# A change to a kernel

A Trainium2 kernel in Tile for eight cores. Each change is traced through the code before it is run; then its result is given, and at the end why.

## The inputs

From the reference program:

~~~python
kernel_name = 'mk_seq_postln_d1_jaxref_r8_9aef4d'
~~~

The reference program's inputs, by name, type and shape, before any split over the cores:

~~~text
L0_attn_x: bfloat16 [2, 2048, 128]
L0_attn_Wq: bfloat16 [128, 512]
L0_attn_Wk: bfloat16 [128, 512]
L0_attn_Wv: bfloat16 [128, 128]
L0_attn_Wb: bfloat16 [128, 4]
L0_attn_Wg: bfloat16 [128, 128]
L0_attn_Wo: bfloat16 [128, 128]
L0_attn_norm_w: bfloat16 [32]
L0_ffn_gate_w: bfloat16 [8, 128]
L0_ffn_w1: bfloat16 [8, 128, 448]
L0_ffn_w2: bfloat16 [8, 448, 128]
L0_ffn_w3: bfloat16 [8, 128, 448]
~~~

## The kernel

This version passes the check below.

~~~python
import numpy as np
import ml_dtypes
import concourse.bass as bass
from concourse import mybir
BF = mybir.dt.bfloat16
F32 = mybir.dt.float32
U32 = mybir.dt.uint32
U16 = mybir.dt.uint16
I32 = mybir.dt.int32
ACT = mybir.ActivationFunctionType
ALU = mybir.AluOpType
AX = mybir.AxisListType
NOSYNC = mybir.DependencyInfo(mybir.DependencyClass.NoSync, mybir.DependencyReason.DATA)
HEADS = ("core_b", "hbm")
N_EXP, F_DIM, CAP = 8, 448, 640.0
LEVELS = (2, 4, 8, 16, 32, 64)
def input_shard_spec():
    return {
        "L0_attn_Wq": (None, HEADS),
        "L0_attn_Wk": (None, HEADS),
        "L0_attn_Wv": (None, HEADS),
        "L0_attn_Wb": (None, HEADS),
        "L0_attn_Wg": (None, HEADS),
    }
def _bf(a):
    return np.ascontiguousarray(a, dtype=np.float32).astype(ml_dtypes.bfloat16)
def _tables():
    i = np.arange(128)
    row, col = i[:, None], i[None, :]
    up_incl = (row <= col).astype(np.float32)
    low1 = ((row == col + 1) & (col % 2 == 0))[:, 0::2]
    up1 = ((row == col - 1) & (col % 2 == 1))[:, 1::2]
    parts = {"up_incl": up_incl, "low1": low1, "up1": up1}
    for n in LEVELS:
        off = (row // n == col // n - 1) & ((col // n) % 2 == 1)
        parts["lv%d" % n] = off.reshape(128, 64 // n, 2, n)[:, :, 1, :].reshape(128, 64)
    parts["t16"] = (row // 16 == col // 16) & (row <= col)
    parts["ones16"] = row // 16 == np.arange(8)[None, :]
    offs, at = {}, 0
    for nm, p in parts.items():
        offs[nm] = (at, at + p.shape[1])
        at += p.shape[1]
    tab = np.concatenate([np.asarray(p, np.float32) for p in parts.values()], axis=1)
    k = np.arange(64)
    kr, kc, mc = k[:, None] // 8, k[:, None] % 8, col // 16
    less = np.stack([(kc < mc) | ((kc == mc) & (kr < r)) for r in range(8)])
    return tab, offs, less
def kernel(tc, ins, outs):
    nc = tc.nc
    x, out = ins["L0_attn_x"], outs[0]
    grp = [list(range(8))]
    pid = nc.sync.partition_id()
    bidx = nc.s_assert_within(pid >> 2, 0, 1)
    tab, coff, less = _tables()
    cdram = nc.inline_tensor(_bf(tab), name="consts_tbl")
    ldram = nc.inline_tensor(_bf(less), name="less_tbl")
    with (
        tc.sbuf_pool(name="per", bufs=1) as per,
        tc.sbuf_pool(name="wrk", bufs=2) as wrk,
        tc.sbuf_pool(name="ffn", bufs=3) as ffn,
    ):
        from contextlib import ExitStack
        pa = ExitStack()
        pF = pa.enter_context(tc.psum_pool(name="pF", bufs=3))
        pP1 = pa.enter_context(tc.psum_pool(name="pP1", bufs=1))
        pQ = pa.enter_context(tc.psum_pool(name="pQ", bufs=2))
        pS = pa.enter_context(tc.psum_pool(name="pS", bufs=1))
        warm = per.tile([128, 2], F32, name="warm")
        nc.vector.memset(warm[:], 0.0)
        nc.scalar.activation(warm[:, 0:1], warm[:, 1:2], ACT.Silu)
        wsrc = per.tile([128, 512], BF, name="wsrc")
        nc.vector.memset(wsrc[:], 0.0)
        wps = pQ.tile([128, 512], F32, name="wps", tag="Q")
        for i in range(9):
            nc.tensor.matmul(wps[:], lhsT=wsrc[:, 0:128], rhs=wsrc[:], start=True, stop=True)
        ident = per.tile([128, 128], BF, name="ident")
        nc.gpsimd.memset(ident[:], 0.0)
        nc.gpsimd.affine_select(ident[:], ident[:], pattern=[[-1, 128]], base=0, channel_multiplier=1, compare_op=ALU.not_equal, fill=1.0)
        xn = per.tile([128, 16, 128], BF, name="xn")
        wqk = per.tile([128, 2, 128], BF, name="wqk")
        wvgb = per.tile([128, 65], BF, name="wvgb")
        con = per.tile([128, tab.shape[1]], BF, name="con")
        nw16 = per.tile([128, 32], BF, name="nw16")
        nc.scalar.dma_start(out=wqk[:, 0, :], in_=ins["L0_attn_Wk"][:, :])
        nc.scalar.dma_start(out=con[:], in_=cdram[:, :])
        nc.gpsimd.dma_start(out=wvgb[:, 0:32], in_=ins["L0_attn_Wv"][:, :])
        nc.gpsimd.dma_start(out=wvgb[:, 32:64], in_=ins["L0_attn_Wg"][:, :])
        nc.gpsimd.dma_start(out=wvgb[:, 64:65], in_=ins["L0_attn_Wb"][:, :])
        nc.gpsimd.dma_start(out=nw16[:], in_=ins["L0_attn_norm_w"][:].unsqueeze(0).to_broadcast([128, 32]))
        for g in range(4):
            nc.sync.dma_start(
                out=xn[:, g * 4:(g + 1) * 4, :],
                in_=x[bass.ds(bidx, 1), g * 512:(g + 1) * 512, :].rearrange("o (c p) f -> p (o c) f", p=128),
            )
            if g == 0:
                nc.sync.dma_start(out=wqk[:, 1, :], in_=ins["L0_attn_Wq"][:, :])
        wo = per.tile([128, 128], BF, name="wo")
        nc.sync.dma_start(out=wo[:], in_=ins["L0_attn_Wo"][:, :])
        gw = per.tile([8, 128], BF, name="gw")
        nc.sync.dma_start(out=gw[:], in_=ins["L0_ffn_gate_w"][:, :])
        xr = per.tile([128, 2, 2, 128], BF, name="xr")
        for h in range(2):
            for b in range(2):
                nc.sync.dma_start(
                    out=xr[:, h, b, :],
                    in_=x[b].rearrange("(h c r t) f -> h r c t f", h=2, c=8, r=8)[h, bass.ds(pid, 1)].rearrange("o c t f -> (o c) t f"),
                )
        sless = per.tile([64, 128], BF, name="sless")
        nc.sync.dma_start(out=sless[:], in_=ldram[bass.ds(pid, 1)].rearrange("o k m -> (o k) m"))
        w1 = per.tile([128, 8, F_DIM], BF, name="w1")
        w3 = per.tile([128, 8, F_DIM], BF, name="w3")
        w2 = per.tile([128, 4, 8, 128], BF, name="w2")
        nc.gpsimd.memset(w2[64:128, :, 3, :], 0.0)
        nc.gpsimd.memset(w2[0:64, :, 4, :], 0.0)
        w2d = ins["L0_ffn_w2"]
        for p in range(4):
            nc.sync.dma_start(out=w1[:, 2 * p:2 * p + 2, :], in_=ins["L0_ffn_w1"][2 * p:2 * p + 2].rearrange("e m f -> m e f"))
            nc.sync.dma_start(out=w3[:, 2 * p:2 * p + 2, :], in_=ins["L0_ffn_w3"][2 * p:2 * p + 2].rearrange("e m f -> m e f"))
            nc.sync.dma_start(out=w2[:, p, 0:3, :], in_=w2d[2 * p, 0:384].rearrange("(j q) m -> q j m", q=128))
            nc.sync.dma_start(out=w2[0:64, p, 3, :], in_=w2d[2 * p, 384:448])
            nc.sync.dma_start(out=w2[64:128, p, 4, :], in_=w2d[2 * p + 1, 0:64])
            nc.sync.dma_start(out=w2[:, p, 5:8, :], in_=w2d[2 * p + 1, 64:448].rearrange("(j q) m -> q j m", q=128))
        w1f = w1[:].rearrange("m e f -> m (e f)")
        w3f = w3[:].rearrange("m e f -> m (e f)")
        def cst(nm):
            a, b = coff[nm]
            return con[:, a:b]
        TU, lvb = [], []
        for g in range(4):
            TU.append(per.tile([128, 2, 512], BF, name="TU%d" % g))
        for s in range(2):
            lvb.append(per.tile([128, 6, 512], BF, name="lvb%d" % s))
        def preset(ap, n, eng):
            eng.tensor_copy(ap.rearrange("p l (c f) -> p (l c) f", f=128), ident[:].unsqueeze(1).to_broadcast([128, n, 128]))
        preset(TU[0][:], 8, nc.vector)
        preset(TU[1][:], 8, nc.vector)
        preset(lvb[0][:], 24, nc.vector)
        preset(lvb[1][:], 24, nc.vector)
        nhalf = per.tile([128, 4], F32, name="nhalf")
        nc.gpsimd.memset(nhalf[:], -0.5)
        ones1 = per.tile([128, 1], BF, name="ones1")
        nc.gpsimd.memset(ones1[:], 1.0)
        nwb = per.tile([128, 32], F32, name="nwb")
        nc.gpsimd.tensor_copy(nwb[:], nw16[:])
        S_ps = pS.tile([128, 32], F32, name="S_ps")
        uO = pS.tile([128, 3, 4, 32], F32, name="uO")
        st = {"S": None, "prev": None}
        G = [dict() for _ in range(4)]
        def front(g):
            d = G[g]
            tp = pF.tile([128, 512], BF, name="tp", tag="F")
            for c in range(4):
                nc.tensor.transpose(tp[:, c * 128:(c + 1) * 128], xn[:, g * 4 + c, :], ident[:])
            xT = wrk.tile([128, 512], BF, name="xT")
            nc.vector.tensor_copy(xT[:], tp[:])
            pkT = pF.tile([128, 512], F32, name="pkT", tag="F")
            nc.tensor.matmul(pkT[:], lhsT=wqk[:, 0, :], rhs=xT[:], start=True, stop=True)
            pv = pF.tile([128, 280], F32, name="pv", tag="F")
            pv4 = pv[:, 0:260].rearrange("p (c f) -> p c f", c=4)
            for c in range(4):
                nc.tensor.matmul(pv4[:, c, :], lhsT=xT[:, c * 128:(c + 1) * 128], rhs=wvgb[:], start=True, stop=True)
            sq = wrk.tile([128, 512], BF, name="sq")
            nc.scalar.activation(sq[:], pkT[:], ACT.Square)
            kT = wrk.tile([128, 512], BF, name="kT")
            nc.scalar.copy(kT[:], pkT[:])
            for c in range(4):
                nc.tensor.matmul(pv[:, 264 + c:265 + c], lhsT=sq[:, c * 128:(c + 1) * 128], rhs=ones1[:], start=True, stop=True)
            bt = wrk.tile([128, 4], F32, name="bt")
            nc.scalar.activation(bt[:], pv4[:, :, 64], ACT.Tanh, scale=0.5)
            w = wrk.tile([128, 4], F32, name="w")
            nc.vector.tensor_scalar(w[:], pv[:, 264:268], 1e-12, None, ALU.add)
            nc.vector.tensor_scalar(bt[:], bt[:], 0.5, 0.5, ALU.mult, ALU.add)
            rec = wrk.tile([128, 4], F32, name="rec")
            nc.vector.reciprocal(rec[:], w[:])
            nd = wrk.tile([128, 4], F32, name="nd")
            nc.vector.scalar_tensor_tensor(nd[:], bt[:], -1.0, rec[:], ALU.mult, ALU.mult)
            pG = pF.tile([128, 4, 128], F32, name="pG", tag="F")
            for c in range(4):
                sl = slice(c * 128, (c + 1) * 128)
                nc.tensor.matmul(pG[:, c, :], lhsT=kT[:, sl], rhs=kT[:, sl], start=True, stop=True)
            Mi = wrk.tile([128, 512], BF, name="Mi", bufs=3)
            nc.vector.tensor_tensor(Mi[:].rearrange("p (c f) -> p c f", c=4), pG[:], nd[:].unsqueeze(2).to_broadcast([128, 4, 128]), ALU.mult)
            d["T"], d["U"] = TU[g][:, 0, :], TU[g][:, 1, :]
            l1 = pF.tile([128, 2, 4, 64], F32, name="l1", tag="F")
            for c in range(4):
                Mc = Mi[:, c * 128:(c + 1) * 128]
                nc.tensor.matmul(l1[:, 1, c, :], lhsT=Mc, rhs=ident[:].rearrange("p (k w) -> p k w", w=2)[:, :, 1], start=True, stop=True)
            for c in range(4):
                Mc = Mi[:, c * 128:(c + 1) * 128]
                nc.tensor.matmul(l1[:, 0, c, :], lhsT=ident[:], rhs=Mc.rearrange("p (k w) -> p k w", w=2)[:, :, 0], start=True, stop=True)
            nc.vector.copy_predicated(
                d["U"].rearrange("p (c k w) -> p c k w", c=4, w=2)[:, :, :, 1],
                cst("up1").bitcast(U16).unsqueeze(1).to_broadcast([128, 4, 64]), l1[:, 1])
            nc.vector.copy_predicated(
                d["T"].rearrange("p (c k w) -> p c k w", c=4, w=2)[:, :, :, 0],
                cst("low1").bitcast(U16).unsqueeze(1).to_broadcast([128, 4, 64]), l1[:, 0])
            d.update(kT=kT, Mi=Mi, xT=xT, pv4=pv4, bt=bt, w=w, nd=nd)
        def front2(g):
            d = G[g]
            kT, xT, pv4, bt, w, nd = (d[k] for k in ("kT", "xT", "pv4", "bt", "w", "nd"))
            y = wrk.tile([128, 4], F32, name="y")
            nc.gpsimd.tensor_tensor(y[:], w[:], nhalf[:], ALU.pow)
            nc.gpsimd.tensor_tensor(y[:], y[:], bt[:], ALU.mult)
            vt = per.tile([128, 4, 32], BF, name="vt%d" % g)
            nc.vector.tensor_tensor(vt[:], pv4[:, :, 0:32], y[:].unsqueeze(2).to_broadcast([128, 4, 32]), ALU.mult)
            sg = wrk.tile([128, 4, 32], F32, name="sg")
            nc.scalar.activation(sg[:], pv4[:, :, 32:64], ACT.Silu)
            pq = pF.tile([128, 512], F32, name="pq", tag="F")
            nc.tensor.matmul(pq[:], lhsT=wqk[:, 1, :], rhs=xT[:], start=True, stop=True)
            qT = per.tile([128, 512], BF, name="qT%d" % g)
            nc.scalar.activation(qT[:], pq[:], ACT.Copy, scale=float(128 ** -0.5))
            pk = pF.tile([128, 4, 128], F32, name="pk", tag="F")
            for c in range(4):
                nc.tensor.matmul(pk[:, c, :], lhsT=xT[:, c * 128:(c + 1) * 128], rhs=wqk[:, 0, :], start=True, stop=True)
            kt = per.tile([128, 4, 128], BF, name="kt%d" % g)
            nc.scalar.copy(kt[:], pk[:])
            kd = per.tile([128, 4, 128], BF, name="kd%d" % g)
            nc.gpsimd.tensor_tensor(kd[:], kt[:], nd[:].unsqueeze(2).to_broadcast([128, 4, 128]), ALU.mult)
            pP = pF.tile([128, 4, 128], F32, name="pP", tag="F")
            for c in range(4):
                sl = slice(c * 128, (c + 1) * 128)
                nc.tensor.matmul(pP[:, c, :], lhsT=kT[:, sl], rhs=qT[:, sl], start=True, stop=True)
            PT = per.tile([128, 4, 128], BF, name="PT%d" % g)
            nc.vector.tensor_tensor(PT[:], pP[:], cst("up_incl").unsqueeze(1).to_broadcast([128, 4, 128]), ALU.mult)
            px = pF.tile([128, 2, 2, 128], F32, name="px", tag="F")
            for q in range(2):
                ca, cb = slice(q * 256, q * 256 + 128), slice(q * 256 + 128, q * 256 + 256)
                nc.tensor.matmul(px[:, 0, q, :], lhsT=kT[:, cb], rhs=kT[:, ca], start=True, stop=True)
                nc.tensor.matmul(px[:, 1, q, :], lhsT=kT[:, ca], rhs=qT[:, cb], start=True, stop=True)
            Mx = per.tile([128, 2, 128], BF, name="Mx%d" % g)
            nc.vector.tensor_tensor(Mx[:], px[:, 0], nd[:].rearrange("p (q w) -> p q w", w=2)[:, :, 1:2].to_broadcast([128, 2, 128]), ALU.mult)
            Px = per.tile([128, 2, 128], BF, name="Px%d" % g)
            nc.scalar.copy(Px[:], px[:, 1])
            gwt = per.tile([128, 4, 32], F32, name="gwt%d" % g)
            nc.gpsimd.tensor_tensor(gwt[:], sg[:], nwb[:].unsqueeze(1).to_broadcast([128, 4, 32]), ALU.mult)
            d.update(kt=kt, kd=kd, vt=vt, qT=qT, PT=PT, gwt=gwt, Mx=Mx, Px=Px)
        def lv_views(g, li):
            d = G[g]
            n = LEVELS[li]
            def ck(ap, w):
                return ap.rearrange("p (c k w n) -> p c k w n", c=4, w=2, n=n)[:, :, :, w, :]
            def fl(ap, w):
                return ap.rearrange("p (k w n) -> p k w n", w=2, n=n)[:, :, w, :]
            return n, d["T"], d["U"], d["Mi"], lvb[g % 2][:, li, :], ck, fl
        def lv_a(g, li):
            n, T, U, Mi, P1, ck, fl = lv_views(g, li)
            p1 = pP1.tile([128, 4, 64], F32, name="p1", tag="P")
            for c in range(4):
                nc.tensor.matmul(p1[:, c, :].rearrange("p (k n) -> p k n", n=n), lhsT=Mi[:, c * 128:(c + 1) * 128], rhs=ck(U, 1)[:, c], start=True, stop=True)
            nc.vector.copy_predicated(
                ck(P1, 1),
                cst("lv%d" % n).bitcast(U16).rearrange("p (k n) -> p k n", n=n).unsqueeze(1).to_broadcast([128, 4, 64 // n, n]),
                p1[:].rearrange("p c (k n) -> p c k n", n=n))
        def lv_b(g, li):
            n, T, U, Mi, P1, ck, fl = lv_views(g, li)
            last = n == 64
            ptu = pQ.tile([128, 2, 256], F32, name="ptu", tag="Q")
            for c in range(4):
                nc.tensor.matmul(ptu[:, 1, c * 64:(c + 1) * 64].rearrange("p (k n) -> p k n", n=n), lhsT=T[:, c * 128:(c + 1) * 128], rhs=ck(P1, 1)[:, c], start=True, stop=True)
            for c in range(0, 4, 2 if last else 1):
                nc.tensor.matmul(ptu[:, 0, c * 64:(c + 1) * 64].rearrange("p (k n) -> p k n", n=n), lhsT=P1[:, c * 128:(c + 1) * 128], rhs=ck(T, 0)[:, c], start=True, stop=True)
            nc.scalar.copy(fl(U, 1), ptu[:, 1, :].rearrange("p (k n) -> p k n", n=n))
            if not last:
                nc.scalar.copy(fl(T, 0), ptu[:, 0, :].rearrange("p (k n) -> p k n", n=n))
            else:
                nc.scalar.copy(T.rearrange("p (c h) -> p c h", h=64)[:, 0::4], ptu[:, 0, :].rearrange("p (c h) -> p c h", h=64)[:, 0::2])
        def invert2(ga, gb):
            lv_a(ga, 0)
            lv_a(gb, 0)
            for li in range(6):
                lv_b(ga, li)
                if li < 5:
                    lv_a(ga, li + 1)
                lv_b(gb, li)
                if li < 5:
                    lv_a(gb, li + 1)
        def wmat(g):
            d = G[g]
            T, U, kd = d["T"], d["U"], d["kd"]
            ux = pQ.tile([128, 2, 2, 128], F32, name="ux", tag="Q")
            for q in range(2):
                nc.tensor.matmul(ux[:, 0, q, :], lhsT=d["Mx"][:, q, :], rhs=U[:, q * 256 + 128:q * 256 + 256], start=True, stop=True)
            p2 = wrk.tile([128, 2, 128], BF, name="p2")
            nc.scalar.copy(p2[:], ux[:, 0])
            for q in range(2):
                nc.tensor.matmul(ux[:, 1, q, :], lhsT=T[:, q * 256:q * 256 + 128], rhs=p2[:, q, :], start=True, stop=True)
            Ux = per.tile([128, 2, 128], BF, name="Ux%d" % g)
            nc.vector.tensor_copy(Ux[:], ux[:, 1])
            pW = pQ.tile([128, 4, 128], F32, name="pW", tag="Q")
            for c in range(4):
                nc.tensor.matmul(pW[:, c, :], lhsT=kd[:, c, :], rhs=U[:, c * 128:(c + 1) * 128], start=True, stop=c % 2 == 0)
                if c % 2:
                    nc.tensor.matmul(pW[:, c, :], lhsT=kd[:, c - 1, :], rhs=Ux[:, c // 2, :], start=False, stop=True)
            nW = per.tile([128, 4, 128], BF, name="nW%d" % g)
            nc.scalar.copy(nW[:], pW[:])
            d.update(nW=nW, Ux=Ux)
        def chain(g):
            d = G[g]
            kt, vt, qT, PT, Px, nW, U, Ux = (d[k] for k in ("kt", "vt", "qT", "PT", "Px", "nW", "U", "Ux"))
            o = 1 + g % 2
            def mm(dst, lhsT, rhs, start=False):
                return nc.tensor.matmul(dst, lhsT=lhsT, rhs=rhs, start=start, stop=True, skip_group_check=True)
            for c in range(4):
                m = mm(uO[:, 0, c, :], U[:, c * 128:(c + 1) * 128], vt[:, c, :], c == 0)
                if c == 0 and st["prev"] is not None:
                    tc.add_manual_dep(m.ins, st["prev"].ins.name, NOSYNC, reason="bank bits")
                if c % 2:
                    mm(uO[:, 0, c, :], Ux[:, c // 2, :], vt[:, c - 1, :])
            for q in range(2):
                a, b = 2 * q, 2 * q + 1
                first, last = g == 0 and q == 0, g == 3 and q == 1
                if not first:
                    for c in (a, b):
                        mm(uO[:, 0, c, :], nW[:, c, :], st["S"][:])
                u = wrk.tile([128, 2, 32], BF, name="u")
                nc.vector.tensor_copy(u[:], uO[:, 0, a:b + 1, :])
                if not last:
                    for c in (a, b):
                        mm(S_ps[:], kt[:, c, :], u[:, c - a, :], first and c == a)
                if not first:
                    for c in (a, b):
                        mm(uO[:, o, c, :], qT[:, c * 128:(c + 1) * 128], st["S"][:])
                mm(uO[:, o, a, :], PT[:, a, :], u[:, 0, :])
                mm(uO[:, o, b, :], Px[:, q, :], u[:, 0, :])
                st["prev"] = mm(uO[:, o, b, :], PT[:, b, :], u[:, 1, :])
                if not last:
                    S = wrk.tile([128, 32], BF, name="S_sb")
                    nc.vector.tensor_copy(S[:], S_ps[:])
                    st["S"] = S
        og = [per.tile([128, 8, 32], BF, name="og%d" % h) for h in range(2)]
        def headnorm(g):
            d = G[g]
            o = 1 + g % 2
            osq = wrk.tile([128, 4, 32], F32, name="osq")
            nc.scalar.activation(osq[:], uO[:, o], ACT.Square)
            oss = wrk.tile([128, 4], F32, name="oss")
            nc.vector.tensor_reduce(oss[:], osq[:], AX.X, ALU.add)
            ors = wrk.tile([128, 4], F32, name="ors")
            nc.vector.tensor_scalar(oss[:], oss[:], 1.0 / 32, 1e-5, ALU.mult, ALU.add)
            nc.gpsimd.tensor_tensor(ors[:], oss[:], nhalf[:], ALU.pow)
            t = wrk.tile([128, 4, 32], F32, name="ogt")
            nc.vector.tensor_tensor(t[:], uO[:, o], d["gwt"][:], ALU.mult)
            nc.vector.tensor_tensor(og[g // 2][:, (g % 2) * 4:(g % 2) * 4 + 4, :], t[:], ors[:].unsqueeze(2).to_broadcast([128, 4, 32]), ALU.mult)
        rec = []
        def a2a(h):
            rg = per.tile([128, 8, 32], BF, name="rg%d" % h)
            with tc.collective(replica_groups=grp, shared_outs=[rg[:]], sems=1) as cc:
                (s,) = cc.sems
                inc = cc.remote_dma_broadcast_einops(rg[:], og[h][:], remote_sem=s, rearrange="R (S t) c d -> S (c t) R d")
                cc.wait_inc(s, inc, acquire=[rg[:]])
            rec.append(rg)
        front(0)
        front(1)
        front2(0)
        invert2(0, 1)
        front2(1)
        preset(TU[2][:], 8, nc.gpsimd)
        preset(TU[3][:], 8, nc.gpsimd)
        front(2)
        front(3)
        wmat(0)
        chain(0)
        wmat(1)
        chain(1)
        headnorm(0)
        headnorm(1)
        a2a(0)
        front2(2)
        front2(3)
        invert2(2, 3)
        wmat(2)
        chain(2)
        headnorm(2)
        wmat(3)
        chain(3)
        headnorm(3)
        a2a(1)
        gT = per.tile([128, 8], BF, name="gT")
        tpg = pF.tile([128, 8], BF, name="tpg", tag="F")
        nc.tensor.transpose(tpg[:], gw[:], ident[0:8, 0:8])
        nc.vector.tensor_copy(gT[:], tpg[:])
        iot = per.tile([128, 8], F32, name="iot")
        nc.gpsimd.iota(iot[:], [[1, 8]], base=0, channel_multiplier=0, allow_small_or_imprecise_dtypes=True)
        ones64 = per.tile([64, 128], BF, name="ones64")
        nc.gpsimd.memset(ones64[:], 1.0)
        allts = []
        def ln_stats(src, nm):
            sts = wrk.tile([128, 2, 6], F32, name="lst")
            mv = wrk.tile([128, 2, 2], F32, name="lmv")
            rs = wrk.tile([128, 2], F32, name="lrs")
            for b in range(2):
                nc.vector.bn_stats(sts[:, b, :], src[:, b, :])
            for b in range(2):
                nc.vector.bn_aggr(mv[:, b, :], sts[:, b, :])
            ve = wrk.tile([128, 2], F32, name="lve")
            nc.vector.tensor_scalar(ve[:], mv[:, :, 1], 1e-5, None, ALU.add)
            nc.gpsimd.tensor_tensor(rs[:], ve[:], nhalf[:, 0:2], ALU.pow)
            return mv, rs
        def pre(h, pool, tag):
            rg = rec[h]
            tpo = pool.tile([128, 256], BF, name="tpo", tag=tag)
            for b in range(2):
                nc.tensor.transpose(tpo[:, b * 128:(b + 1) * 128], rg[:, b * 4:(b + 1) * 4, :].rearrange("p r d -> p (r d)"), ident[:])
            oT = wrk.tile([128, 256], BF, name="oT")
            nc.vector.tensor_copy(oT[:], tpo[:])
            pY = pool.tile([128, 2, 128], F32, name="pY", tag=tag)
            for b in range(2):
                nc.tensor.matmul(pY[:, b, :], lhsT=oT[:, b * 128:(b + 1) * 128], rhs=wo[:], start=True, stop=True)
            z = wrk.tile([128, 2, 128], F32, name="z")
            nc.vector.tensor_tensor(z[:], pY[:], xr[:, h], ALU.add)
            mv, rs = ln_stats(z, "a")
            x1b = per.tile([128, 2, 128], BF, name="x1b%d" % h)
            x1 = per.tile([128, 2, 128], F32, name="x1_%d" % h)
            for b in range(2):
                nc.vector.tensor_scalar(x1b[:, b, :], z[:, b, :], mv[:, b, 0:1], rs[:, b:b + 1], ALU.subtract, ALU.mult)
            tpx = pool.tile([128, 256], BF, name="tpx", tag=tag)
            for b in range(2):
                nc.tensor.transpose(tpx[:, b * 128:(b + 1) * 128], x1b[:, b, :], ident[:])
            x1T = per.tile([128, 256], BF, name="x1T%d" % h)
            nc.vector.tensor_copy(x1T[:], tpx[:])
            return (x1, x1b), x1T
        def router(h, x1T, pool, tag):
            pl = pool.tile([128, 2, 8], F32, name="pl", tag=tag)
            for b in range(2):
                nc.tensor.matmul(pl[:, b, :], lhsT=x1T[:, b * 128:(b + 1) * 128], rhs=gT[:], start=True, stop=True)
            lg = wrk.tile([128, 2, 8], F32, name="lg")
            nc.vector.tensor_copy(lg[:], pl[:])
            top = wrk.tile([128, 2, 8], F32, name="top")
            tix = wrk.tile([128, 2, 8], U32, name="tix")
            for b in range(2):
                nc.vector.max(top[:, b, :], lg[:, b, :])
                nc.vector.max_index(tix[:, b, :], top[:, b, :], lg[:, b, :])
            tif = wrk.tile([128, 2, 8], F32, name="tif")
            nc.vector.tensor_copy(tif[:], tix[:])
            mk = wrk.tile([128, 2, 8], F32, name="mk")
            mk2 = wrk.tile([128, 2, 8], F32, name="mk2")
            iob = iot[:].unsqueeze(1).to_broadcast([128, 2, 8])
            nc.vector.tensor_tensor(mk[:], iob, tif[:, :, 0:1].to_broadcast([128, 2, 8]), ALU.is_equal)
            nc.vector.tensor_tensor(mk2[:], iob, tif[:, :, 1:2].to_broadcast([128, 2, 8]), ALU.is_equal)
            mkb = wrk.tile([128, 16], BF, name="mkb")
            nc.vector.tensor_tensor(mkb[:], mk[:].rearrange("p b e -> p (b e)"), mk2[:].rearrange("p b e -> p (b e)"), ALU.add)
            ptt = pool.tile([8, 16], F32, name="ptt", tag=tag)
            nc.tensor.matmul(ptt[:], lhsT=cst("ones16"), rhs=mkb[:], start=True, stop=True)
            tot = wrk.tile([8, 16], BF, name="tot")
            nc.vector.tensor_copy(tot[:], ptt[:])
            allt = per.tile([64, 16], BF, name="allt%d" % h)
            with tc.collective(replica_groups=grp, shared_outs=[allt[:]], sems=1) as cc:
                (s,) = cc.sems
                inc = cc.remote_dma_broadcast_einops(allt[:], tot[:], remote_sem=s, repeat="R p f -> S (R p) f")
                cc.wait_inc(s, inc, acquire=[allt[:]])
            allts.append(allt)
            nc.vector.tensor_tensor(lg[:], lg[:], top[:, :, 0:1].to_broadcast([128, 2, 8]), ALU.subtract)
            ex = wrk.tile([128, 2, 8], F32, name="ex")
            th = wrk.tile([128, 2, 8], F32, name="th")
            nc.scalar.activation(th[:], lg[:], ACT.Tanh, scale=0.5)
            nc.vector.tensor_scalar(ex[:], th[:], -1.0, 1.0, ALU.mult, ALU.add)
            nc.vector.reciprocal(ex[:], ex[:])
            nc.vector.scalar_tensor_tensor(ex[:], th[:], 1.0, ex[:], ALU.add, ALU.mult)
            den = wrk.tile([128, 2], F32, name="den")
            nc.vector.tensor_reduce(den[:], ex[:], AX.X, ALU.add)
            nc.vector.reciprocal(den[:], den[:])
            nc.vector.tensor_tensor(ex[:], ex[:], mkb[:].rearrange("p (b e) -> p b e", b=2), ALU.mult)
            nc.vector.tensor_tensor(ex[:], ex[:], den[:].unsqueeze(2).to_broadcast([128, 2, 8]), ALU.mult)
            pc = pool.tile([128, 16], F32, name="pc", tag=tag)
            nc.tensor.matmul(pc[:], lhsT=cst("t16"), rhs=mkb[:], start=True, stop=False)
            for i in range(h):
                nc.tensor.matmul(pc[:], lhsT=ones64[:], rhs=allts[i][:], start=False, stop=False)
            nc.tensor.matmul(pc[:], lhsT=sless[:], rhs=allt[:], start=False, stop=True)
            kp = wrk.tile([128, 16], F32, name="kp")
            nc.vector.tensor_scalar(kp[:], pc[:], CAP, None, ALU.is_le)
            pe = per.tile([128, 2, 8], F32, name="pe%d" % h)
            nc.vector.tensor_tensor(pe[:], ex[:], kp[:].rearrange("p (b e) -> p b e", b=2), ALU.mult)
            return pe
        def experts(h, x1, x1T, gate, bank, pyp):
            acc, res = x1
            py = None
            for i in range(14):
                pool, tag = bank(i)
                h1 = pool.tile([128, 2, 256], F32, name="h1", tag=tag)
                for a in range(2):
                    t = 2 * i + a
                    nc.tensor.matmul(h1[:, a, :], lhsT=w1f[:, t * 128:(t + 1) * 128], rhs=x1T[:], start=True, stop=True)
                sl = ffn.tile([128, 2, 256], BF, name="sl")
                nc.scalar.activation(sl[:], h1[:], ACT.Silu)
                pool, tag = bank(i + 1)
                h3 = pool.tile([128, 2, 256], F32, name="h3", tag=tag)
                for a in range(2):
                    t = 2 * i + a
                    nc.tensor.matmul(h3[:, a, :], lhsT=w3f[:, t * 128:(t + 1) * 128], rhs=x1T[:], start=True, stop=True)
                ac = ffn.tile([128, 2, 256], BF, name="ac")
                nc.vector.tensor_tensor(ac[:], h3[:], sl[:], ALU.mult)
                for a in range(2):
                    t = 2 * i + a
                    p, j = t // 7, t % 7
                    if j == 0:
                        py = pyp.tile([128, 2, 2, 128], F32, name="py")
                    for slot in ([j] if j < 3 else [3, 4] if j == 3 else [j + 1]):
                        e = slot // 4
                        for b in range(2):
                            nc.tensor.matmul(
                                py[:, e, b, :], lhsT=ac[:, a, b * 128:(b + 1) * 128], rhs=w2[:, p, slot, :],
                                start=j == 0 and b == 0, stop=slot in (3, 7), skip_group_check=True)
                    if j == 6:
                        pe = gate()
                        for e in range(2):
                            k = 2 * p + e
                            if p == 3:
                                for b in range(2):
                                    nc.vector.scalar_tensor_tensor(acc[:, b, :], py[:, e, b, :], pe[:, b, k:k + 1], acc[:, b, :], ALU.mult, ALU.add)
                            else:
                                gy = ffn.tile([128, 2, 128], F32, name="gy")
                                for b in range(2):
                                    nc.scalar.activation(gy[:, b, :], py[:, e, b, :], ACT.Copy, scale=pe[:, b, k:k + 1])
                                nc.gpsimd.tensor_tensor(acc[:], gy[:], (res if k == 0 else acc)[:], ALU.add)
        def finish(h, x1):
            mv, rs = ln_stats(x1, "b")
            fin = per.tile([128, 2, 128], BF, name="fin%d" % h)
            for b in range(2):
                nc.vector.tensor_scalar(fin[:, b, :], x1[:, b, :], mv[:, b, 0:1], rs[:, b:b + 1], ALU.subtract, ALU.mult)
            buf = nc.dram_tensor("gath%d" % h, [2, 8, 8, 16, 128], BF)
            with tc.collective(replica_groups=grp, shared_outs=[buf[:]], sems=1) as cc:
                (s,) = cc.sems
                inc = 0
                for b in range(2):
                    inc += cc.remote_dma_broadcast_einops(buf[b], fin[:, b, :], remote_sem=s, repeat="R (c t) f -> S c R t f", sizes={"c": 8, "t": 16})
                cc.wait_inc(s, inc, acquire=[buf[:]])
            nc.sync.dma_start(
                out=out[:, h * 1024:(h + 1) * 1024, :].rearrange("b (x y) f -> b x (y f)", x=16),
                in_=buf.rearrange("b c r t f -> b (c r t f)").rearrange("b (x y) -> b x y", x=16),
            )
        x1_0, x1T_0 = pre(0, pF, "F")
        pe0 = router(0, x1T_0, pF, "F")
        pa.close()
        with (
            tc.psum_pool(name="ph", bufs=5, reuse_waits="tile") as ph,
            tc.psum_pool(name="py", bufs=1, reuse_waits="tile") as pyp,
            tc.psum_pool(name="pm", bufs=2, reuse_waits="tile") as pm,
        ):
            x1_1, x1T_1 = pre(1, pm, "m")
            pe1 = router(1, x1T_1, pm, "m")
            experts(0, x1_0, x1T_0, lambda: pe0, lambda i: (ph, "h"), pyp)
            finish(0, x1_0[0])
            experts(1, x1_1, x1T_1, lambda: pe1, lambda i: (ph, "h"), pyp)
            finish(1, x1_1[0])
~~~

## The check

Each version is built for the chip and then run in the instruction-level simulator with its race detector on. The run must end, and the outputs must be finite and agree with the reference within bounds. A version can fail by a data race, a semaphore race, a deadlock, NaN or inf, wrong values, a read of memory that it has not written, or a refusal by the build. The simulator fills memory that was never written with NaN and refuses most reads of bytes that still belong to an earlier tile. Tile gives a tile its slot at its first write; tiles of one tag take their slots in the order in which the code first writes them, while other ready work may be reordered; a deadlock over slots is found when the kernel is built.

## Change 1, to the kernel above

~~~diff
--- before.py
+++ after.py
@@ -61,8 +61,8 @@
     ):
         from contextlib import ExitStack
         pa = ExitStack()
-        pF = pa.enter_context(tc.psum_pool(name="pF", bufs=3))
-        pP1 = pa.enter_context(tc.psum_pool(name="pP1", bufs=1))
+        pF = pa.enter_context(tc.psum_pool(name="pF", bufs=2))
+        pP1 = pa.enter_context(tc.psum_pool(name="pP1", bufs=2))
         pQ = pa.enter_context(tc.psum_pool(name="pQ", bufs=2))
         pS = pa.enter_context(tc.psum_pool(name="pS", bufs=1))
         warm = per.tile([128, 2], F32, name="warm")
@@ -151,34 +151,37 @@
             tp = pF.tile([128, 512], BF, name="tp", tag="F")
             for c in range(4):
                 nc.tensor.transpose(tp[:, c * 128:(c + 1) * 128], xn[:, g * 4 + c, :], ident[:])
-            xT = wrk.tile([128, 512], BF, name="xT")
+            xT = per.tile([128, 512], BF, name="xT%d" % g)
             nc.vector.tensor_copy(xT[:], tp[:])
             pkT = pF.tile([128, 512], F32, name="pkT", tag="F")
             nc.tensor.matmul(pkT[:], lhsT=wqk[:, 0, :], rhs=xT[:], start=True, stop=True)
+            sq = wrk.tile([128, 512], BF, name="sq")
+            nc.scalar.activation(sq[:], pkT[:], ACT.Square)
+            kT = per.tile([128, 512], BF, name="kT%d" % g)
+            nc.scalar.copy(kT[:], pkT[:])
             pv = pF.tile([128, 280], F32, name="pv", tag="F")
             pv4 = pv[:, 0:260].rearrange("p (c f) -> p c f", c=4)
             for c in range(4):
                 nc.tensor.matmul(pv4[:, c, :], lhsT=xT[:, c * 128:(c + 1) * 128], rhs=wvgb[:], start=True, stop=True)
-            sq = wrk.tile([128, 512], BF, name="sq")
-            nc.scalar.activation(sq[:], pkT[:], ACT.Square)
-            kT = wrk.tile([128, 512], BF, name="kT")
-            nc.scalar.copy(kT[:], pkT[:])
             for c in range(4):
                 nc.tensor.matmul(pv[:, 264 + c:265 + c], lhsT=sq[:, c * 128:(c + 1) * 128], rhs=ones1[:], start=True, stop=True)
-            bt = wrk.tile([128, 4], F32, name="bt")
+            pvs = per.tile([128, 280], F32, name="pvs%d" % g)
+            nc.scalar.copy(pvs[:, 0:268], pv[:, 0:268])
+            pv4 = pvs[:, 0:260].rearrange("p (c f) -> p c f", c=4)
+            bt = per.tile([128, 4], F32, name="bt%d" % g)
             nc.scalar.activation(bt[:], pv4[:, :, 64], ACT.Tanh, scale=0.5)
-            w = wrk.tile([128, 4], F32, name="w")
-            nc.vector.tensor_scalar(w[:], pv[:, 264:268], 1e-12, None, ALU.add)
-            nc.vector.tensor_scalar(bt[:], bt[:], 0.5, 0.5, ALU.mult, ALU.add)
+            w = per.tile([128, 4], F32, name="w%d" % g)
+            nc.vector.tensor_scalar(w[:], pvs[:, 264:268], 1e-12, None, ALU.add)
             rec = wrk.tile([128, 4], F32, name="rec")
             nc.vector.reciprocal(rec[:], w[:])
-            nd = wrk.tile([128, 4], F32, name="nd")
+            nc.vector.tensor_scalar(bt[:], bt[:], 0.5, 0.5, ALU.mult, ALU.add)
+            nd = per.tile([128, 4], F32, name="nd%d" % g)
             nc.vector.scalar_tensor_tensor(nd[:], bt[:], -1.0, rec[:], ALU.mult, ALU.mult)
             pG = pF.tile([128, 4, 128], F32, name="pG", tag="F")
             for c in range(4):
                 sl = slice(c * 128, (c + 1) * 128)
                 nc.tensor.matmul(pG[:, c, :], lhsT=kT[:, sl], rhs=kT[:, sl], start=True, stop=True)
-            Mi = wrk.tile([128, 512], BF, name="Mi", bufs=3)
+            Mi = per.tile([128, 512], BF, name="Mi%d" % g)
             nc.vector.tensor_tensor(Mi[:].rearrange("p (c f) -> p c f", c=4), pG[:], nd[:].unsqueeze(2).to_broadcast([128, 4, 128]), ALU.mult)
             d["T"], d["U"] = TU[g][:, 0, :], TU[g][:, 1, :]
             l1 = pF.tile([128, 2, 4, 64], F32, name="l1", tag="F")
@@ -202,7 +205,7 @@
             nc.gpsimd.tensor_tensor(y[:], w[:], nhalf[:], ALU.pow)
             nc.gpsimd.tensor_tensor(y[:], y[:], bt[:], ALU.mult)
             vt = per.tile([128, 4, 32], BF, name="vt%d" % g)
-            nc.vector.tensor_tensor(vt[:], pv4[:, :, 0:32], y[:].unsqueeze(2).to_broadcast([128, 4, 32]), ALU.mult)
+            nc.gpsimd.tensor_tensor(vt[:], pv4[:, :, 0:32], y[:].unsqueeze(2).to_broadcast([128, 4, 32]), ALU.mult)
             sg = wrk.tile([128, 4, 32], F32, name="sg")
             nc.scalar.activation(sg[:], pv4[:, :, 32:64], ACT.Silu)
             pq = pF.tile([128, 512], F32, name="pq", tag="F")
@@ -261,19 +264,16 @@
                 nc.tensor.matmul(ptu[:, 0, c * 64:(c + 1) * 64].rearrange("p (k n) -> p k n", n=n), lhsT=P1[:, c * 128:(c + 1) * 128], rhs=ck(T, 0)[:, c], start=True, stop=True)
             nc.scalar.copy(fl(U, 1), ptu[:, 1, :].rearrange("p (k n) -> p k n", n=n))
             if not last:
-                nc.scalar.copy(fl(T, 0), ptu[:, 0, :].rearrange("p (k n) -> p k n", n=n))
+                (nc.vector.tensor_copy if (g + li) % 4 == 0 else nc.scalar.copy)(fl(T, 0), ptu[:, 0, :].rearrange("p (k n) -> p k n", n=n))
             else:
                 nc.scalar.copy(T.rearrange("p (c h) -> p c h", h=64)[:, 0::4], ptu[:, 0, :].rearrange("p (c h) -> p c h", h=64)[:, 0::2])
-        def invert2(ga, gb):
-            lv_a(ga, 0)
-            lv_a(gb, 0)
-            for li in range(6):
-                lv_b(ga, li)
-                if li < 5:
-                    lv_a(ga, li + 1)
-                lv_b(gb, li)
-                if li < 5:
-                    lv_a(gb, li + 1)
+        def invert():
+            seq = [(g, li) for li in range(6) for g in range(4)]
+            for i in range(len(seq) + 2):
+                if i < len(seq):
+                    lv_a(*seq[i])
+                if i >= 2:
+                    lv_b(*seq[i - 2])
         def wmat(g):
             d = G[g]
             T, U, kd = d["T"], d["U"], d["kd"]
@@ -349,32 +349,19 @@
                 inc = cc.remote_dma_broadcast_einops(rg[:], og[h][:], remote_sem=s, rearrange="R (S t) c d -> S (c t) R d")
                 cc.wait_inc(s, inc, acquire=[rg[:]])
             rec.append(rg)
-        front(0)
-        front(1)
-        front2(0)
-        invert2(0, 1)
-        front2(1)
         preset(TU[2][:], 8, nc.gpsimd)
         preset(TU[3][:], 8, nc.gpsimd)
-        front(2)
-        front(3)
-        wmat(0)
-        chain(0)
-        wmat(1)
-        chain(1)
-        headnorm(0)
-        headnorm(1)
-        a2a(0)
-        front2(2)
-        front2(3)
-        invert2(2, 3)
-        wmat(2)
-        chain(2)
-        headnorm(2)
-        wmat(3)
-        chain(3)
-        headnorm(3)
-        a2a(1)
+        for g in range(4):
+            front(g)
+        invert()
+        for g in range(4):
+            front2(g)
+        for g in range(4):
+            wmat(g)
+            chain(g)
+            headnorm(g)
+            if g % 2:
+                a2a(g // 2)
         gT = per.tile([128, 8], BF, name="gT")
         tpg = pF.tile([128, 8], BF, name="tpg", tag="F")
         nc.tensor.transpose(tpg[:], gw[:], ident[0:8, 0:8])
~~~

### Trace

1. The hunks in order.
 (a) PSUM pools: `pF` goes from 3 to 2 slots, `pP1` from 1 to 2.
 (b) `front`: `xT`, `kT`, `bt`, `w`, `nd`, `Mi` become per-group tiles in `per`. `sq` and `kT` are computed before `pv`. A new tile `pvs` takes columns 0:268 of `pv`, and `pv4` is rebound to it.
 (c) `front2`: the `vt` multiply moves from VectorE to GpSimd.
 (d) `lv_b`: some `T` copies move to VectorE.
 (e) `invert2` becomes `invert`, which interleaves four groups with `lv_b` two steps behind `lv_a`.
 (f) Top level: all `front`, then `invert`, all `front2`, then `wmat`/`chain`/`headnorm` per group, with `a2a` after odd groups.

2. PSUM banks. `pF` 2, `pP1` 2, `pQ` 2, and `pS` holds two names, `S_ps` and `uO` (3*4*32*4 = 1536 bytes, one bank each). The total is 8 of 8, as before (3+1+2+2). It fits.

3. Do two `pF` slots deadlock? In `front(0)` the order of first writes is `tp`, `pkT`, `pv`, `pG`, `l1`. `pv` needs a slot: `tp` ends at the `xT` copy, which needs only `tp`. The second set of `pv` matmuls needs `sq`, which needs `pkT` only. `pG` needs `kT`, and takes a slot after `pkT`'s two ScalarE reads. `l1` needs `Mi`, and takes a slot after `pvs` has copied `pv`. In the old code `pv` lived into `front2`; now its last reader is `nc.scalar.copy(pvs[:, 0:268], pv[:, 0:268])`. In `front2`, `pq`, `pk`, `pP` and `px` are each read into SBUF by operations that need no later F tile. No cycle.

4. Are all bytes read by the new copy written? The copy reads `pv` columns 0 to 267.
 The writers of `pv` are two loops. `pv4 = pv[:, 0:260]` split in 4 gives 65 columns each: c=0 writes 0:65, c=1 65:130, c=2 130:195, c=3 195:260. The second loop writes `pv[:, 264 + c:265 + c]`: columns 264, 265, 266, 267.
 Columns 260, 261, 262 and 263 have no writer, yet they lie inside 0:268. The old code read only `pv4[:, :, 64]`, `pv4[:, :, 0:32]`, `pv4[:, :, 32:64]` and `pv[:, 264:268]`, so it never touched the gap.
 `start=True` does not fill the gap: the Trainium skill's PSUM page says `first_mm` clears the written bits, not data, and bytes of the region the matmul does not write keep their old data.

5. What lies in those four columns? They are bytes 1040 to 1055 of the slot's bank. With two slots taken in turn, `front(0)` gives `tp` slot 0, `pkT` slot 1, `pv` slot 0. `tp` is bf16 with 512 columns, bytes 0 to 1023, so bytes 1040 to 1055 of slot 0 have not been written by any F tile: memory never written. `pv` could instead follow `pkT`, a full 2048-byte bank; then the bytes belong to that earlier tile.
 In `front(1)`, after `pG` (slot 1) and `l1` (slot 0), `tp` gets 1, `pkT` 0, `pv` 1. Slot 1 last had its bytes 1040 to 1055 written by `pG` of group 0, a full bank, so the copy reads another tile's data. Either way the read is illegal under the check, whatever the slot order.

6. Does it matter that `pvs[:, 260:264]` is unused later? Later reads are `pv4` (0:260) and `pvs[:, 264:268]`, so the bad columns never reach arithmetic. The read itself is still made by ScalarE on its first pass through `front(0)`, and the check covers reads. The suspicion stands.

7. `front2` on GpSimd: `vt` now reads `pv4`, `y` and writes `vt`. `pv4` comes from `d.update(... pv4=pv4 ...)` after rebinding, so it is `pvs`, in SBUF. GpSimd may not touch PSUM, and it does not here. Legal. `y` is written by GpSimd just before; Tile supplies the wait.

8. Per-group tiles: `xT%d`, `kT%d`, `bt%d`, `w%d`, `nd%d`, `Mi%d`, `pvs%d` are written in `front(g)` and stored in `d`, so the late `front2(g)` finds its own group's data. Growth is about 4 KiB each for `xT`, `kT`, `Mi` and 4.4 KiB for `pvs`, less the old `wrk` slots; small against the usable space.

9. `lv_b` copies: `fl(T, 0)` from PSUM through VectorE writes bf16 to SBUF; legal on that engine. At g=0, li=0 the choice is VectorE. At li=5 the `last` branch is untouched.

10. `invert` and `lvb`. `lv_views` still returns `lvb[g % 2][:, li, :]`, with two `lvb` tiles. `seq` starts (0,0),(1,0),(2,0),(3,0),(0,1). At i=0 `lv_a(0,0)` writes `lvb[0][:, 0]`; at i=1 `lv_a(1,0)` writes `lvb[1][:, 0]`. At i=2 `lv_a(2,0)` runs first in the code and writes `lvb[0][:, 0]` at the same masked places; only then does `lv_b(0,0)` read `P1` there.
 So is group 0's `P1` lost? Yes: the mask depends on `n` only, so every masked entry becomes group 2's. Likewise i=3 (group 3 over group 1), a middle trip i=6 (`lv_a(2,1)` before `lv_b(0,1)`), and i=23 (`lv_a(3,5)` before `lv_b(1,5)`). Groups 2 and 3 read their own data, for example `lv_b(2,0)` at i=4. Tile keeps code order for these accesses, so this is no race: groups 0 and 1 get a wrong inverse, and finite wrong values follow.

11. `lv_a(g, li+1)` reads `U` after `lv_b(g, li)`: group 0's `lv_b(0,0)` is at i=2, `lv_a(0,1)` at i=4. In order. `pP1` with two slots and `pQ` with two are each released by copies that need no later tile of the tag.

12. Tail order: `preset(TU[2])` and `preset(TU[3])` precede `front`; `chain(g)` and `headnorm(g)` follow each other, so `uO[:, 1 + g % 2]` is read before group g+2 rewrites it. `og[0]` is complete at `a2a(0)` after g=1. `rec` gets entries in order. No fault.

13. Weighing. Two faults are certain on every schedule: the read of `pv` columns 260 to 263 by the `pvs` copy, and the overwritten `lvb` levels. The first is met in `front(0)`, before `invert` starts, and is stopped at the read; the wrong values would appear only in the final comparison. NaN could be carried into `pvs` columns that nothing uses, but the direct description is a read of memory never written, or of another tile's bytes. The forecast is a failure by that read.

Verdict before the run: it reads memory that it has not written, or goes out of bounds (chance of passing: 3 in 100).

### Result

The version deadlocked.

~~~text
concourse.bass_interp.DeadlockException: Deadlock detected!
Tile w1_299 (needed by I-300, InstTensorScalarPtr from kernel.py::174) is waiting for a slot of tag 'w1' (without tag= or offset=, a tile's tag is its name) of pool 'per' (bufs=1); all of that tag's slots are held by w1_171.
If the tiles on a line above must be live at the same time, raise bufs= for their tag or give some of them another tag.
Core 0, ins I-302, InstReciprocal from kernel.py::176 deadlocked waiting for instruction I-300, InstTensorScalarPtr from kernel.py::174 to complete in instruction I-302
Core 0, ins I-305, InstTensorScalarPtr from kernel.py::179 deadlocked waiting for instruction I-302, InstReciprocal from kernel.py::176 to complete in instruction I-305
Core 0, ins I-312, InstTensorTensor from kernel.py::185 deadlocked waiting for instruction I-305, InstTensorScalarPtr from kernel.py::179 to complete in instruction I-312
Core 0, ins I-314, InstMatmult from kernel.py::190 deadlocked waiting for instruction I-312, InstTensorTensor from kernel.py::185 to complete in instruction I-314
Core 0, ins I-315, InstMatmult from kernel.py::190 deadlocked waiting for instruction I-312, InstTensorTensor from kernel.py::185 to complete in instruction I-315
Core 0, ins I-315, InstMatmult from kernel.py::190 deadlocked waiting for instruction I-314, InstMatmult from kernel.py::190 to start in instruction I-315
Core 0, ins I-316, InstMatmult from kernel.py::190 deadlocked waiting for instruction I-314, InstMatmult from kernel.py::190 to start in instruction I-316
Core 0, ins I-317, InstMatmult from kernel.py::190 deadlocked waiting for instruction I
~~~

## Trying a fix

The message says `w1_299`, needed by I-300, waits for the only slot of tag `w1` in pool `per`, held by `w1_171`. A tile's default tag is its name. The changed `name="w%d" % g` yields "w1" in `front(1)`, the name of the expert weights, which `experts` still needs after the groups finish. Their slot cannot pass to the group tile, on whose value `rec`, `nd`, `Mi` and everything later wait. The same slip gives "w2" and "w3" at groups 2 and 3. A distinct prefix mends all three; more slots would only hide the shared tag. The other new per-group names match no printed name. Steps 4 and 10 hold for separate faults: the gap of `pv` must stay unread, and four groups in flight need four `lvb` tiles, preset like the first two.

~~~diff
--- before.py
+++ after.py
@@ -129,5 +129,5 @@
         for g in range(4):
             TU.append(per.tile([128, 2, 512], BF, name="TU%d" % g))
-        for s in range(2):
+        for s in range(4):
             lvb.append(per.tile([128, 6, 512], BF, name="lvb%d" % s))
         def preset(ap, n, eng):
@@ -135,6 +135,6 @@
         preset(TU[0][:], 8, nc.vector)
         preset(TU[1][:], 8, nc.vector)
-        preset(lvb[0][:], 24, nc.vector)
-        preset(lvb[1][:], 24, nc.vector)
+        for s in range(4):
+            preset(lvb[s][:], 24, nc.vector)
         nhalf = per.tile([128, 4], F32, name="nhalf")
         nc.gpsimd.memset(nhalf[:], -0.5)
@@ -167,9 +167,10 @@
                 nc.tensor.matmul(pv[:, 264 + c:265 + c], lhsT=sq[:, c * 128:(c + 1) * 128], rhs=ones1[:], start=True, stop=True)
             pvs = per.tile([128, 280], F32, name="pvs%d" % g)
-            nc.scalar.copy(pvs[:, 0:268], pv[:, 0:268])
+            nc.scalar.copy(pvs[:, 0:260], pv[:, 0:260])
+            nc.scalar.copy(pvs[:, 264:268], pv[:, 264:268])
             pv4 = pvs[:, 0:260].rearrange("p (c f) -> p c f", c=4)
             bt = per.tile([128, 4], F32, name="bt%d" % g)
             nc.scalar.activation(bt[:], pv4[:, :, 64], ACT.Tanh, scale=0.5)
-            w = per.tile([128, 4], F32, name="w%d" % g)
+            w = per.tile([128, 4], F32, name="wn%d" % g)
             nc.vector.tensor_scalar(w[:], pvs[:, 264:268], 1e-12, None, ALU.add)
             rec = wrk.tile([128, 4], F32, name="rec")
@@ -245,5 +246,5 @@
             def fl(ap, w):
                 return ap.rearrange("p (k w n) -> p k w n", w=2, n=n)[:, :, w, :]
-            return n, d["T"], d["U"], d["Mi"], lvb[g % 2][:, li, :], ck, fl
+            return n, d["T"], d["U"], d["Mi"], lvb[g][:, li, :], ck, fl
         def lv_a(g, li):
             n, T, U, Mi, P1, ck, fl = lv_views(g, li)
~~~

The names `wn0` to `wn3` are free, so the group tiles no longer wait for the expert weights. The two copies read only written columns of `pv`, and each group keeps its own six levels. Two more `lvb` tiles add 12288 bytes per partition, which the usable 208 KiB should hold; PSUM stays at 8 banks. The remaining risk is a hidden ordering fault in the reordered matmuls of `wmat` or `chain`, whose code is unchanged. A pass is likely. Chance of passing: 86 in 100.

The patched version passed the check.

The pass confirms that `wn%d` cures the slot deadlock; the patched version was not run on a chip. No added order shows in the patch. The split `pvs` copy and the four `lvb` tiles were not run alone, so the pass does not prove either necessary. Its two added `lvb` tiles take 12288 bytes per partition, and each `front` has one ScalarE copy more. The try was wrong that four groups need four `lvb` tiles: `lv_b` reads a level two steps after `lv_a` writes it, and only group 3 would share a tile with group 0, three steps later, so three tiles indexed by `g % 3` would do (not run). Writing the sums at `pv[:, 260 + c:261 + c]`, copying `0:264` and reading `pvs[:, 260:264]` for `w` would instead close the gap with one copy (not run).

## Why change 1 failed

The rule comes from the message: without `tag=` or `offset=`, a tile's tag is its name, so one pool gives equal names the same slots. Before the change the tile was in `wrk` under the tag `w`, apart from the weights in `per`.

The cycle has no exit because the weights' last readers, the `w1f` matmuls of `experts(1, ...)`, need `x1T_1`, hence `a2a(1)`, the chain and `front(1)` itself.

On a chip. The build stops while the instructions are being ordered, so no program exists and nothing reaches a chip.

The trace in hindsight. Step 8 went wrong. It lists `w%d` among the per-group tiles and checks that `d` carries them, but does not compare the new names with those already in `per`. Expanding the name for g = 1, 2, 3 would have shown the shared slots.

Step 3 looked for slot cycles, but only among the PSUM tiles of `pF`; it never tried the tags of `per`. Step 13 then ranked a simulated read first, though a slot deadlock stops the build earlier.

The gap of steps 4 to 6 is real in the code: columns 260 to 263 have no writer, yet `pv[:, 0:268]` reads them (failure not run). The patched version copies `0:260` and `264:268`. The overwritten `lvb` levels of step 10 also recount correctly (failure not run). The patched version has four tiles, `lvb[g]`, with all of them preset.

To carry over. When a change renames a tile or moves it to another pool, expand a formatted name for every index and compare it with the names already in that pool. An equal name without `tag=` or `offset=` is an equal tag. If all slots of that tag are held by tiles whose release depends on the new tile, the cycle is closed; with `bufs=1` a single holder is enough.
